# A change to a kernel

A Trainium2 kernel in raw Bass. Each change is traced through the code before it is run; then its result is given, and at the end why.

## The inputs

From the reference program:

~~~python
kernel_name = 'mk_seq_postln_d1_jaxref_r8_c61703'
_drawn_inputs = setup_inputs
def setup_inputs(seed: int=0):
    np.random.seed(seed)
    _w = jnp.asarray
    def _L0_attn_setup():
        import jax, jax.numpy as jnp
        import numpy as np
        D_MODEL = 256
        N_HEADS = 16
        HEAD_DIM = D_MODEL // N_HEADS
        ROPE_THETA = 10000.0
        BATCH = 2
        SEQ_LEN = 256
        def _apply_rope(x):
            S = x.shape[2]
            inv_freq = 1.0 / ROPE_THETA ** (jnp.arange(0, HEAD_DIM, 2, dtype=jnp.float32) / HEAD_DIM)
            t = jnp.arange(S, dtype=jnp.float32)
            freqs = jnp.outer(t, inv_freq)
            cos = jnp.cos(freqs)
            sin = jnp.sin(freqs)
            x1 = x[..., 0::2]
            x2 = x[..., 1::2]
            rot = jnp.stack([x1 * cos - x2 * sin, x1 * sin + x2 * cos], axis=-1)
            return rot.reshape(x.shape)
        key = jax.random.key(seed)
        ks = jax.random.split(key, 5)
        scale = 1.0 / np.sqrt(D_MODEL)
        x = jax.random.normal(ks[0], (BATCH, SEQ_LEN, D_MODEL), dtype=jnp.float32)
        Wq = jax.random.normal(ks[1], (D_MODEL, D_MODEL), dtype=jnp.float32) * scale
        Wk = jax.random.normal(ks[2], (D_MODEL, D_MODEL), dtype=jnp.float32) * scale
        Wv = jax.random.normal(ks[3], (D_MODEL, D_MODEL), dtype=jnp.float32) * scale
        Wo = jax.random.normal(ks[4], (D_MODEL, D_MODEL), dtype=jnp.float32) * scale
        return {'x': x, 'Wq': Wq, 'Wk': Wk, 'Wv': Wv, 'Wo': Wo}
    _L0_attn_in = _L0_attn_setup()
    def _L0_ffn_setup():
        import jax, jax.numpy as jnp
        import numpy as np
        def _sparsify_2to4(h):
            B, S, I = h.shape
            g = h.reshape(B, S, I // 4, 4)
            a = jnp.abs(g)
            _, idx = jax.lax.top_k(a, 2)
            pos = jnp.arange(4)
            mask = (pos == idx[..., 0:1]) | (pos == idx[..., 1:2])
            return (g * mask.astype(g.dtype)).reshape(B, S, I)
        key = jax.random.key(seed)
        k1, k2, k3, k4 = jax.random.split(key, 4)
        B, S, H, I = (4, 256, 256, 1024)
        x = jax.random.normal(k1, (B, S, H), dtype=jnp.float32)
        w_gate = jax.random.normal(k2, (H, I), dtype=jnp.float32) / np.sqrt(H)
        w_up = jax.random.normal(k3, (H, I), dtype=jnp.float32) / np.sqrt(H)
        w_down = jax.random.normal(k4, (I, H), dtype=jnp.float32) / np.sqrt(I)
        return {'x': x, 'w_gate': w_gate, 'w_up': w_up, 'w_down': w_down}
    _L0_ffn_in = _L0_ffn_setup()
    _d = {'L0_attn_x': _L0_attn_in['x'], 'L0_attn_Wq': _L0_attn_in['Wq'], 'L0_attn_Wk': _L0_attn_in['Wk'], 'L0_attn_Wv': _L0_attn_in['Wv'], 'L0_attn_Wo': _L0_attn_in['Wo'], 'L0_ffn_w_gate': _L0_ffn_in['w_gate'], 'L0_ffn_w_up': _L0_ffn_in['w_up'], 'L0_ffn_w_down': _L0_ffn_in['w_down']}
    _x0 = _d['L0_attn_x']
    _d['L0_attn_x'] = jax.random.normal(jax.random.fold_in(jax.random.key(seed), 1), (8, 512, 256), dtype=_x0.dtype)
    del _x0
    return _d
def setup_inputs(seed=0):
    import zlib
    import numpy as np
    out = dict(_drawn_inputs(seed))
    spreads = {}
    factors = {}
    for name, (base, spread) in spreads.items():
        noise = np.random.default_rng([zlib.crc32(name.encode()), seed]).standard_normal(out[name].shape)
        drawn = base * np.exp(spread * noise) if base else spread * noise
        out[name] = jnp.asarray(drawn.astype(out[name].dtype))
    for name, factor in factors.items():
        out[name] = (out[name] * factor).astype(out[name].dtype)
    return out
~~~

## The kernel

This version passes the check below. Parts that the changes do not touch are left out, as marked.

~~~python
import itertools
from contextlib import ExitStack
import concourse.bass as bass
from concourse import mybir
f32 = mybir.dt.float32
f32r = mybir.dt.float32r
bf16 = mybir.dt.bfloat16
ALU = mybir.AluOpType
ACT = mybir.ActivationFunctionType
AX = mybir.AxisListType
P = 128
B, S, D = 8, 512, 256
H, DH = 16, 16
I = 1024
NT = S // P
NC = D // P
HH = H // 2
EPS = 1e-5
# ... lines 19 to 21 left out
ROWS = 64
# ... lines 23 to 65 left out
TILE_AT = [(part, k, at) for (k, part), at in zip(itertools.product(range(8), range(2)),
# ... lines 67 to 96 left out
class Shared:
    def __init__(self, nc, ctx):
        def sb(name, shape, dt=f32):
            return ctx.enter_context(nc.sbuf_tensor(name, shape, dt))
        def sem(name):
            return ctx.enter_context(nc.semaphore(name))
# ... lines 103 to 111 left out
        self.y_sb = sb("y_sb", [P, NT, D])
# ... lines 113 to 115 left out
        self.xh = [sb(f"xh{i}", [P, NC, S], f32r) for i in range(2)]
        self.xl = [sb(f"xl{i}", [P, NC, S], f32r) for i in range(2)]
# ... lines 118 to 124 left out
        self.pv_ps = ctx.enter_context(nc.psum_tensor("pv_ps", [P, S], f32))
        self.mi_ps = [ctx.enter_context(nc.psum_tensor(f"mi_ps{i}", [P, S], f32)) for i in range(3)]
# ... lines 127 to 129 left out
        self.mag = [self.part_h[:].bitcast(f32), self.prob13[:]]
        halves = self.oT_sb0[:].rearrange("p g n -> p (g n)").bitcast(bf16).rearrange("p (a k n) -> p a k n", a=2, n=S)
        self.c_x, self.c_yz = halves[:, 0], halves[:, 1]
# ... lines 133 to 139 left out
        self.xt_l = sem("xt_l")
        self.g_done = sem("g_done")
        self.u_done = sem("u_done")
        self.silu_s = sem("silu_s")
        self.h_s = sem("h_s")
        self.mag_s = sem("mag_s")
        self.cmp_s = sem("cmp_s")
        self.hm_hs = sem("hm_hs")
        self.hm_ls = [sem(f"hm_ls{a}") for a in range(HALVES)]
# ... lines 149 to 154 left out
        down = [t[:].rearrange("p a n -> p (a n)") for t in (self.xT_sb, self.qk_raw)]
        return [gate, up, *down]
    def compare_firsts(self, a, tok):
        nc, m, cmp_s = self.nc, self.mag[a][:, :, tok], self.cmp_s
        nc.vector.tensor_tensor(self.c_x[:, 0:4:2, tok], m[:, 0:4:2], m[:, 1:4:2], ALU.is_ge).then_inc(cmp_s, 1)
        nc.vector.tensor_tensor(self.c_yz[:, 0:2, tok], m[:, 0:2], m[:, 2:4], ALU.is_ge).then_inc(cmp_s, 1)
    def compare_rest(self, dve, a, tok, base):
        nc, m, c_x, cmp_s = self.nc, self.mag[a][:, :, tok], self.c_x, self.cmp_s
        nc.vector.tensor_tensor(self.c_yz[:, 2:4, tok], m[:, 0:2], m[:, 3:1:-1], ALU.is_ge).then_inc(cmp_s, 1)
        dve.wait_ge(cmp_s, base + 1)
        nc.vector.tensor_scalar(c_x[:, 1, tok], c_x[:, 0, tok], 1.0, None, ALU.add).then_inc(cmp_s, 1)
        nc.vector.tensor_scalar(c_x[:, 3, tok], c_x[:, 2, tok], -1.0, 1.0, ALU.mult, ALU.add).then_inc(cmp_s, 1)
        dve.wait_ge(cmp_s, base + 4)
        nc.vector.tensor_scalar(c_x[:, 0, tok], c_x[:, 0, tok], -1.0, 2.0, ALU.mult, ALU.add).then_inc(cmp_s, 1)
    def count_and_keep(self, dve, tok, base):
        nc, c_x, c_yz, c_st, cmp_s = self.nc, self.c_x, self.c_yz, self.c_st, self.cmp_s
        dve.wait_ge(cmp_s, base + 3)
        nc.vector.tensor_tensor(c_st[:, 0:2, tok], c_yz[:, 0:2, tok], c_yz[:, 2:4, tok], ALU.add).then_inc(cmp_s, 1)
        nc.vector.tensor_tensor(c_st[:, 2:4, tok], c_yz[:, 0:2, tok], c_yz[:, 3:1:-1, tok], ALU.add).then_inc(cmp_s, 1)
        dve.wait_ge(cmp_s, base + 8)
        nc.vector.tensor_tensor(c_yz[:, 0:2, tok], c_st[:, 0:2, tok], c_x[:, 0:2, tok], ALU.is_ge).then_inc(cmp_s, 1)
        nc.vector.tensor_tensor(c_yz[:, 2:4, tok], c_x[:, 2:4, tok], c_st[:, 2:4, tok], ALU.is_ge).then_inc(cmp_s, 1)
    def compare(self, dve, b, a, q):
        nc, h, c_yz, cmp_s = self.nc, self.h[a], self.c_yz, self.cmp_s
        base = CMP * (HALVES * b + a)
        tok = slice(0, S)
        if q == 0:
            dve.wait_ge(self.mag_s, NK * b + 4 * a + 4)
            if not (isinstance(b, int) and b == 0 and a == 0):
                dve.wait_ge(cmp_s, base)
            self.compare_firsts(a, tok)
        elif q == 1:
            self.compare_rest(dve, a, tok, base)
        elif q == 2:
            self.count_and_keep(dve, tok, base)
        else:
            dve.wait_ge(cmp_s, base + 10)
            for r in range(2):
                nc.vector.tensor_tensor(h[:, 2 * r:2 * r + 2, :], h[:, 2 * r:2 * r + 2, :],
                                        c_yz[:, 2 * r:2 * r + 2, :], ALU.mult).then_inc(cmp_s, 1)
def attention_phase(nc, x, xT, wqkvT, woT, cos, sin, ffn_weights, q_parts, k_parts, x1, shared):
    ctx = ExitStack()
    with ctx:
        def sb(name, shape, dt=f32):
            return ctx.enter_context(nc.sbuf_tensor(name, shape, dt))
        def sem(name):
            return ctx.enter_context(nc.semaphore(name))
# ... lines 202 to 210 left out
        mhalf = sb("mhalf", [P, NT])
        low_row = sb("low_row", [P, 2])
        xT_sb = shared.xT_sb
        xh, xl = shared.xh, shared.xl
# ... lines 215 to 234 left out
        y_sb = shared.y_sb
        stats = sb("stats", [P, NT, 6])
        meanvar = sb("meanvar", [P, NT, 2])
        vare = sb("vare", [P, NT])
        rstd = sb("rstd", [P, NT])
        mrstd = sb("mrstd", [P, NT])
        mx_ps, ex_ps = shared.mx_ps, shared.ex_ps
        pv_ps, mi_ps = shared.pv_ps, shared.mi_ps
# ... lines 243 to 277 left out
        stat = sem("stat")
        mv = sem("mv")
        rs = sem("rs")
        ln = sem("ln")
# ... lines 282 to 364 left out
        def _(sp):
# ... lines 366 to 380 left out
            def spill_part(b, i):
                a, odd = divmod(i, 2)
                dst = (q_parts, k_parts)[a][b % 2]
                high, low = [DH * e + DH // 2 * odd for e in ((1, 0), (0, 1))[a]]
# ... lines 385 to 454 left out
        def _(pool):
# ... lines 456 to 462 left out
            for hp in range(2):
# ... lines 464 to 469 left out
                nc.gpsimd.affine_select(out=half_id[rows], in_=half_id[rows], compare_op=ALU.not_equal, fill=1.0,
                                        base=0, pattern=[[ROWS, 2], [-1, P]], channel_multiplier=1).then_inc(idb_s, 1)
# ... lines 472 to 537 left out
        def _(act):
# ... lines 539 to 547 left out
            def ev_qk(b, t):
# ... lines 549 to 555 left out
                nc.scalar.activation(qk_raw[:, t % 2, :], bank_of("QK", b, t)[:], ACT.Copy,
                                     scale=0.25 if b > 0 and t < 2 else 1.0).then_inc(evacuated("QK", b, t), 1)
# ... lines 558 to 603 left out
            def spill_first_high(i):
                a, odd = divmod(i, 2)
                high = DH * (1, 0)[a] + DH // 2 * odd
# ... lines 607 to 634 left out
            def apply_norm(b, u):
                act.wait_ge(rs, LN_PER * (b + 1))
                for t in (2 * u, 2 * u + 1):
                    nc.scalar.activation(y_sb[:, t, :], y_sb[:, t, :], ACT.Identity, bias=mrstd[:, t:t + 1],
                                         scale=rstd[:, t:t + 1]).then_inc(ln, 1)
# ... lines 640 to 684 left out
            for g in range(G_FROM, G_TO):
# ... lines 686 to 698 left out
                for n in last_at(g - 1, [at for _, _, at in TILE_AT]):
                    part, k, _ = TILE_AT[n]
# ... lines 701 to 718 left out
        def _(dve):
# ... lines 720 to 809 left out
            def split_ffn_weight(n):
                j, w, a = n // 4, n // 2 % 2, n % 2
                part, c = divmod(j, NC)
                pair = (shared.gate, shared.up)[w]
                high, low = [pair[:, i, c, 4 * a:4 * a + 4, :] for i in range(2)]
# ... lines 815 to 826 left out
                nc.vector.tensor_tensor(shared.x1l[i // NC][:, i % NC, :], bank_of("X", B - 1, i)[:],
                                        shared.x1h[i // NC][:, i % NC, :].bitcast(f32),
                                        ALU.subtract).then_inc(evacuated("X", B - 1, i), 1)
# ... lines 830 to 857 left out
            for g in range(G_FROM, G_TO):
# ... lines 859 to 884 left out
                for n in last_at(g - 1, [at for _, _, at in TILE_AT]):
                    part, k, _ = TILE_AT[n]
# ... lines 887 to 896 left out
        def _(pe):
# ... lines 898 to 902 left out
            def three_terms(out, lh, ll, rh, rl):
                terms = [(a, r, c) for c in range(NC) for a, r in ((lh, rh), (lh, rl), (ll, rh))]
# ... lines 905 to 907 left out
            def project_qk(b, t):
# ... lines 909 to 913 left out
                tok, par = slice(P * t, P * t + P), b % 2
# ... lines 915 to 923 left out
            def project_v(b, t):
# ... lines 925 to 927 left out
                tok, par = slice(P * t, P * t + P), b % 2
# ... lines 929 to 968 left out
            def output_product(b, u):
# ... lines 970 to 975 left out
                for v in range(2):
                    tok = slice(P * (2 * u + v), P * (2 * u + v) + P)
# ... lines 978 to 980 left out
            def max_masks(b, f):
# ... lines 982 to 985 left out
                first, step = {Q3: (3, 1), Q02: (0, 3), Q1: (1, 2)}[kind]
# ... lines 987 to 1071 left out
            def first_tile(part, k):
# ... lines 1073 to 1083 left out
                terms = [(hl, x, c) for c in range(NC) for hl, x in ((0, shared.x1h), (0, shared.x1l), (1, shared.x1h))]
# ... lines 1085 to 1088 left out
            def other(op, b, i):
# ... lines 1090 to 1101 left out
                elif op == "X":
# ... lines 1103 to 1119 left out
            for g in range(G_FROM, G_TO):
                b, f = divmod(g - FILL_AT, SLOTS)
# ... lines 1122 to 1126 left out
                for j in range(NG):
                    if (b := batch_at(g, 5 * j + PV_FIRST_AT)) is not None:
                        pv_first(b, j)
                    if (b := batch_at(g, 5 * j + PV_REST_AT)) is not None:
                        pv_rest(b, j)
                for op, b, i in misc_at(g):
                    other(op, b, i)
                for n in last_at(g, [at for _, _, at in TILE_AT]):
                    part, k, _ = TILE_AT[n]
                    first_tile(part, k)
NK = I // P
HALVES = NK // 4
CMP = 12
HIGHS = 2 * HALVES
LN_STEPS = 4
# ... lines 1142 to 1147 stand in the diff
        def sb(name, shape, dt=f32):
            return ctx.enter_context(nc.sbuf_tensor(name, shape, dt))
        def sem(name):
            return ctx.enter_context(nc.semaphore(name))
        def ps(name, shape):
            return ctx.enter_context(nc.psum_tensor(name, shape, f32))
        wg_h, wg_l, wu_h, wu_l = [pair[:, part] for pair in (shared.gate, shared.up) for part in range(2)]
        wd_h, wd_l = [sb(n, [P, NK, D], f32r) for n in ("wd_h", "wd_l")]
        ident = shared.ident
        xr = shared.xr()
        xh, xl = shared.x1h, shared.x1l
        h = shared.h
        g_sb = sb("g_sb", [P, 2, S])
        y_sb = [shared.xT_sb[:].rearrange("p c (t d) -> p (c t) d", d=D), shared.y_sb[:]]
        mhalf = sb("mhalf2", [P, NT])
        vare = sb("vare2", [P, NT])
        mag = shared.mag
        hm_h = [shared.hm_h0, sb("hm_h1", [P, NK, S], f32r)]
        hm_l = [shared.hm_l0, sb("hm_l1", [P, NK, S], f32r)]
        stats = sb("stats2", [P, NT, 6])
        meanvar = [sb(f"meanvar2_{i}", [P, NT, 2]) for i in range(2)]
# ... lines 1169 to 1175 stand in the diff
        const_s = sem("f_const")
        xr_in = shared.xr_in
        y_in = sem("y_in")
        xt_done = shared.xt_done
        xt_h = shared.xt_h
        xt_l = shared.xt_l
        g_done = shared.g_done
        u_done = shared.u_done
        silu_s = shared.silu_s
        h_s = shared.h_s
        mag_s = shared.mag_s
        cmp_s = shared.cmp_s
        hm_hs = shared.hm_hs
        hm_ls = shared.hm_ls
        x1_res, x1_stat, x1_mv, x1_rs, x1_ln = [sem(f"f_x1_{n}") for n in ("res", "stat", "mv", "rs", "ln")]
        d_done = sem("d_done")
        res = sem("f_res")
        stat = sem("f_stat")
        mv = sem("f_mv")
# ... lines 1195 to 1206 stand in the diff
            def load_xr(b):
                sp.wait_ge(xt_done, NC * b)
                sp.dma_start(xr, x1[b].rearrange("(t p) d -> p t d", p=P)).then_inc(xr_in, 16)
            def load_y(b, par):
                sp.dma_start(y_sb[par], x1[b].rearrange("(t p) d -> p t d", p=P)).then_inc(y_in, 16)
            def iteration(b, par, X=True, Dn=True):
                if Dn and not (isinstance(b, int) and b == B - 1):
                    sp.wait_ge(y_in, 16 * (b + 1))
                    load_y(b + 1, 1 - par)
# ... lines 1216 to 1228 stand in the diff
            sp.wait_ge(x1_ln, NT)
            sp.dma_start(x1[B - 1].rearrange("(t p) d -> p t d", p=P), shared.y_sb[:]).then_inc(shared.x1_out, 16)
            sp.wait_ge(shared.x1_out, 16 * B)
            with sp.Fori(0, 2) as i:
# ... lines 1233 to 1240 stand in the diff
            pool.wait_ge(const_s, 1)
            def low_hm(b, par):
                pool.wait_ge(hm_hs, HIGHS * b + 2)
                nc.gpsimd.tensor_tensor(hm_l[par][:, 0:4, :], h[0][:], hm_h[par][:, 0:4, :].bitcast(f32),
                                        ALU.subtract).then_inc(hm_ls[0], 1)
            def deviation(b, par):
                wait_apart(pool, spare_pool, mv, NT * (b + 1))
                nc.gpsimd.tensor_scalar(vare[:], meanvar[par][:, :, 1], EPS, None, ALU.add).then_inc(rs, 1)
                wait_apart(pool, spare_pool, rs, LN_STEPS * b + 1)
                nc.gpsimd.tensor_tensor(rstd[par][:], vare[:], mhalf[:], ALU.pow).then_inc(rs, 1)
                wait_apart(pool, spare_pool, rs, LN_STEPS * b + 2)
                nc.gpsimd.tensor_tensor(mrstd[par][:], meanvar[par][:, :, 0], rstd[par][:], ALU.mult).then_inc(rs, 1)
                wait_apart(pool, spare_pool, rs, LN_STEPS * b + 3)
                nc.gpsimd.tensor_scalar(mrstd[par][:], mrstd[par][:], -1.0, None, ALU.mult).then_inc(rs, 1)
            pool.wait_ge(x1_mv, NT)
            nc.gpsimd.tensor_scalar(vare[:], meanvar[1][:, :, 1], EPS, None, ALU.add).then_inc(x1_rs, 1)
            pool.wait_ge(x1_rs, 1)
            nc.gpsimd.tensor_tensor(rstd[1][:], vare[:], mhalf[:], ALU.pow).then_inc(x1_rs, 1)
            pool.wait_ge(x1_rs, 2)
            nc.gpsimd.tensor_tensor(mrstd[1][:], meanvar[1][:, :, 0], rstd[1][:], ALU.mult).then_inc(x1_rs, 1)
            pool.wait_ge(x1_rs, 3)
            nc.gpsimd.tensor_scalar(mrstd[1][:], mrstd[1][:], -1.0, None, ALU.mult).then_inc(x1_rs, 1)
            with pool.Fori(0, 3) as i:
                low_hm(2 * i + 1, 1)
# ... lines 1265 to 1273 stand in the diff
            def high_down(a):
                nc.scalar.activation(wd_h[:, 4 * a:4 * a + 4, :].rearrange("p k d -> p (k d)"), raw[2 + a],
                                     ACT.Copy).then_inc(w_high, 1)
            def high_x(b, c, par):
                act.wait_ge(xt_done, NC * b + c + 1)
                nc.scalar.activation(xh[par][:, c, :], x_ps[:], ACT.Copy).then_inc(xt_h, 1)
            def silu(b, k):
                act.wait_ge(g_done, NK * b + k + 1)
                if not (isinstance(b, int) and b == 0 and k < 2):
                    act.wait_ge(h_s, NK * b + k - 1)
                nc.scalar.activation(g_sb[:, k % 2, :], g_ps[k % 2], ACT.Silu).then_inc(silu_s, 1)
            def magnitude(b, k):
                a = k // 4
                act.wait_ge(h_s, NK * b + k + 1)
                if k % 4 == 0 and not (isinstance(b, int) and b == 0):
                    act.wait_ge(cmp_s, CMP * (HALVES * (b - 1) + a) + 3)
                nc.scalar.activation(mag[a][:, k % 4, :], h[a][:, k % 4, :], ACT.Abs).then_inc(mag_s, 1)
            def high_hm(b, a, par):
                for r in range(2):
# ... lines 1293 to 1303 stand in the diff
                    nc.scalar.activation(y_sb[par][:, t, :], y_sb[par][:, t, :], ACT.Identity, bias=mrstd[par][:, t:t + 1],
                                         scale=rstd[par][:, t:t + 1]).then_inc(ln, 1)
            def apply_last_norm():
                y = shared.y_sb
                act.wait_ge(x1_rs, 4)
                for t in range(NT):
                    nc.scalar.activation(y[:, t, :], y[:, t, :], ACT.Identity, bias=mrstd[1][:, t:t + 1],
                                         scale=rstd[1][:, t:t + 1]).then_inc(x1_ln, 1)
            def iteration(b, par, G=True, X=True, Dn=True, norm=True):
                if G:
                    for k in range(NK):
                        silu(b + 1, k)
                        if k > 0:
                            magnitude(b + 1, k - 1)
                        if not norm and k in (1, 2):
                            high_down(k - 1)
                        if not norm and k == 6:
                            apply_last_norm()
                        if norm and k == 2:
                            apply_norm(b - 1, 1 - par)
                        if X and k in XT_AFTER:
                            high_x(b + 2, XT_AFTER[k], par)
                        if k == 3 and Dn:
                            high_hm(b, 1, par)
# ... lines 1328 to 1344 stand in the diff
            def last_residual():
                y = shared.y_sb
                dve.wait_ge(shared.x_in, 16 * B)
                for u in range(2):
                    half = y[:, 2 * u:2 * u + 2, :]
                    nc.vector.tensor_tensor(half, last_wo[u][:].rearrange("p (t d) -> p t d", t=2), half,
                                            ALU.add).then_inc(x1_res, 1)
                for t in range(NT):
                    dve.wait_ge(x1_res, t // 2 + 1)
                    nc.vector.bn_stats(stats[:, t, :], y[:, t, :]).then_inc(x1_stat, 1)
                for t in range(NT):
                    dve.wait_ge(x1_stat, t + 1)
                    nc.vector.bn_aggr(meanvar[1][:, t, :], stats[:, t, :]).then_inc(x1_mv, 1)
            def low_down(a):
                dve.wait_ge(w_high, 1 + a)
                nc.vector.tensor_tensor(wd_l[:, 4 * a:4 * a + 4, :].rearrange("p k d -> p (k d)"), raw[2 + a],
                                        wd_h[:, 4 * a:4 * a + 4, :].rearrange("p k d -> p (k d)").bitcast(f32),
                                        ALU.subtract).then_inc(w_low, 1)
            def low_x(b, c, par):
                dve.wait_ge(xt_h, NC * b + c + 1)
                nc.vector.tensor_tensor(xl[par][:, c, :], x_ps[:], xh[par][:, c, :].bitcast(f32),
                                        ALU.subtract).then_inc(xt_l, 1)
            def product(b, k):
                dve.wait_ge(silu_s, NK * b + k + 1)
                dve.wait_ge(u_done, NK * b + k + 1)
                if k % 4 == 0 and not (isinstance(b, int) and b == 0):
# ... lines 1371 to 1392 stand in the diff
                    dve.wait_ge(hm_hs, HIGHS * b + 3 + r)
                    nc.vector.tensor_tensor(hm_l[par][:, k:k + 2, :], h[1][:, 2 * r:2 * r + 2, :],
                                            hm_h[par][:, k:k + 2, :].bitcast(f32), ALU.subtract).then_inc(hm_ls[1], 1)
            def residual(b, t, par):
# ... lines 1397 to 1403 stand in the diff
            def mean_and_variance(b, par):
                for n in range(NT):
                    wait_apart(dve, spare_dve, stat, NT * b + n + 1)
                    nc.vector.bn_aggr(meanvar[par][:, n, :], stats[:, n, :]).then_inc(mv, 1)
            def residual_and_statistics(b, t, par):
                residual(b, t, par)
                if t:
                    statistics(b, t - 1, par)
# ... lines 1412 to 1421 stand in the diff
                        if k == 4 and Dn:
                            low_hm(b, par)
                        product(b + 1, k)
                        if isinstance(b, int) and b == 0 and k in (1, 2):
                            low_down(k - 1)
                        if isinstance(b, int) and b == 0 and k == 3:
                            last_residual()
                        if X and k in XT_AFTER:
                            low_x(b + 2, XT_AFTER[k], par)
                        if k < 3 and Dn:
                            shared.compare(dve, b, 1, k + 1)
                        if k >= 4:
                            shared.compare(dve, b + 1, 0, k - 4)
# ... lines 1435 to 1458 stand in the diff
                first = isinstance(b, int) and b == 0 and k < 2
                if k == 0:
                    pe.wait_ge(xt_l, NC * (b + 1))
                for dst, wh, wl, read, inc in ((g_ps, wg_h, wg_l, silu_s, g_done), (u_ps, wu_h, wu_l, h_s, u_done)):
                    if not first:
                        pe.wait_ge(read, NK * b + k - 1)
                    n = 0
                    for c in range(NC):
                        for w, xx in ((wh, xh), (wh, xl), (wl, xh)):
                            last = nc.tensor.matmul(dst[k % 2], w[:, c, k, :], xx[par][:, c, :],
# ... lines 1469 to 1497 stand in the diff
                    pe.wait_ge(w_low, 2)
                    for a in range(HALVES):
                        pe.wait_ge(hm_ls[a], (1 + a) * (b + 1))
                if t >= 2:
                    pe.wait_ge(res, NT * b + t - 1)
                tok = slice(P * t, P * t + P)
                n = 0
                for k in range(NK):
                    for hm, w in ((hm_h, wd_h), (hm_h, wd_l), (hm_l, wd_h)):
                        last = nc.tensor.matmul(d_ps[t % 2][:, 0:D], hm[par][:, k, tok], w[:, k, :],
                                                start=n == 0, stop=n == 3 * NK - 1)
                        n += 1
                last.then_inc(d_done, 1)
            def transpose_x(b, c):
                if c == 0:
                    pe.wait_ge(xr_in, 16 * (b + 1))
                pe.wait_ge(xt_l, NC * b + c)
                for t in range(NT):
                    last = nc.tensor.transpose(x_ps[:, P * t:P * t + P], xr[:, t, P * c:P * c + P], ident[:])
                last.then_inc(xt_done, 1)
            def iteration(b, par, G=True, X=True, Dn=True):
                if G:
                    for k in range(NK):
                        project(b + 1, k, 1 - par)
                        if X and k in XT_AFTER:
                            transpose_x(b + 2, XT_AFTER[k])
# ... lines 1524 to 1536 stand in the diff
    x1 = nc.dram_tensor("x1", (B, S, D), f32, kind="Internal").ap()
    gate, up = [w.rearrange("(c p) i -> p c i", p=P) for w in (wg, wu)]
    down = wd.rearrange("(a p j) d -> a p (j d)", a=HALVES, j=4)
    with ExitStack() as ctx:
        shared = Shared(nc, ctx)
        attention_phase(nc, x, xT, wqkvT, woT, cos, sin, [gate, up, *(down[a] for a in range(HALVES))],
                        q_parts, k_parts, x1, shared)
        ffn_phase(nc, x1, out, shared)
def kernel(**inputs):
# ... lines 1546 to 1567 left out
    out = nc.dram_tensor("out", (B, S, D), f32, kind="ExternalOutput").ap()
# ... lines 1569 to 1571 left out
~~~

## The check

Each version is built for the chip and then run in the instruction-level simulator with its race detector on. The run must end, and the outputs must be finite and agree with the reference within bounds. A version can fail by a data race, a semaphore race, a deadlock, NaN or inf, wrong values, a read of memory that it has not written, or a refusal by the build. The simulator fills memory that was never written with NaN and refuses most reads of bytes that still belong to an earlier tile.

## Change 1, to the kernel above

~~~diff
--- before.py
+++ after.py
@@ -1142,6 +1142,13 @@
 LAST_CMP = 11
 DOWN_AFTER = {5: (0,), 6: (1,), 7: (2, 3)}
 XT_AFTER = {1: 0, 5: 1}
+HALF = S // 2
+LAST_STEPS = [(u, 4 * a + j) for a in range(HALVES) for u in range(2) for j in range(4)]
+LAST_COMPARE_AFTER = {8: (0, 0), 9: (0, 1), 10: (1, 0), 11: (1, 1), 13: (2, 0), 14: (2, 1)}
+LEFT_COMPARE_AFTER = {0: 1, 2: 2, 4: 3}
+LEFT_HIGH_AFTER, LEFT_LOW_AFTER = 6, 7
+LEFT_DOWN_AFTER = {10: (0,), 12: (1,), 15: (2, 3)}
+LEFT_RESIDUAL_AFTER = {12: 0, 14: 1}
 def ffn_phase(nc, x1, out, shared):
     ctx = ExitStack()
     with ctx:
@@ -1169,7 +1176,7 @@
         rstd = [sb(f"rstd2_{i}", [P, NT]) for i in range(2)]
         mrstd = [sb(f"mrstd{i}", [P, NT]) for i in range(2)]
         g_ps, u_ps = [[banks[:, i, :] for banks in (shared.mx_ps, shared.ex_ps)] for i in range(2)]
-        d_ps, x_ps = shared.mi_ps[0:2], shared.pv_ps
+        d_ps, x_ps, e_ps = shared.mi_ps[0:2], shared.pv_ps, shared.mi_ps[2]
         last_wo = [shared.mi_ps[USES["Wo", B - 1, u][0]] for u in range(2)]
         w_high = sem("f_w_high")
         w_low = sem("f_w_low")
@@ -1195,12 +1202,13 @@
         rs = sem("f_rs")
         ln = sem("f_ln")
         y_out = sem("y_out")
+        last_g, last_u, last_silu, last_h, last_mag, last_high, last_low0, last_low1, last_down, last_res, last_stat, last_mv, last_rs, last_ln = [
+            sem(f"last_{n}") for n in ("g", "u", "silu", "h", "mag", "high", "low0", "low1", "down", "res", "stat", "mv", "rs", "ln")]
         ln_dve = sem("f_ln_dve")
         spare_pool, spare_dve, spare_sp = sem("f_spare_pool"), sem("f_spare_dve"), sem("f_spare_sp")
-        def down_bank(b, t):
-            if isinstance(b, int) and b == B - 1:
-                return (g_ps[0], g_ps[1], u_ps[0], u_ps[1])[t]
-            return d_ps[t % 2][:]
+        def last_down_bank(t):
+            return (e_ps[:, 0:D], e_ps[:, D:], g_ps[0][:, 0:D], g_ps[1][:, 0:D])[t]
+        last_meanvar, last_rstd, last_mrstd = meanvar[1], rstd[1], mrstd[1]
         block = ctx.enter_context(nc.Block())
         @block.sync
         def _(sp):
@@ -1216,13 +1224,17 @@
                 if X:
                     load_xr(b + 3)
                 if Dn:
-                    if isinstance(b, int) and b == B - 1:
-                        sp.wait_ge(ln, NT * b + 2)
-                        sp.wait_ge(ln_dve, 2)
-                    else:
-                        sp.wait_ge(ln, NT * (b + 1))
+                    sp.wait_ge(ln, NT * (b + 1))
                     sp.dma_start(out[b].rearrange("(t p) d -> p t d", p=P), y_sb[par]).then_inc(y_out, 16)
                     wait_apart(sp, spare_sp, y_out, 16 * (b + 1))
+            def store_last():
+                for u in range(2):
+                    sp.wait_ge(last_ln, 2 if u == 0 else 3)
+                    if u:
+                        sp.wait_ge(ln_dve, 1)
+                    sp.dma_start(out[B - 1, HALF * u:HALF * u + HALF].rearrange("(t p) d -> p t d", p=P),
+                                 y_sb[1][:, 2 * u:2 * u + 2, :]).then_inc(y_out, 16)
+                sp.wait_ge(y_out, 16 * (B + 1))
             load_xr(2)
             sp.wait_ge(w_low, 2)
             load_y(0, 0)
@@ -1233,8 +1245,9 @@
                 iteration(2 * i, 0)
                 iteration(2 * i + 1, 1)
             iteration(4, 0)
-            for b in range(5, B):
+            for b in range(5, B - 1):
                 iteration(b, b % 2, X=False)
+            store_last()
         @block.gpsimd
         def _(pool):
             nc.gpsimd.memset(mhalf[:], -0.5).then_inc(const_s, 1)
@@ -1265,9 +1278,23 @@
                 deviation(2 * i, 0)
                 low_hm(2 * i + 2, 0)
                 deviation(2 * i + 1, 1)
-            low_hm(7, 1)
+            for u in range(2):
+                tok = slice(HALF * u, HALF * u + HALF)
+                pool.wait_ge(last_high, u + 1)
+                nc.gpsimd.tensor_tensor(hm_l[1][:, 0:4, tok], h[0][:, :, tok], hm_h[1][:, 0:4, tok].bitcast(f32),
+                                        ALU.subtract).then_inc(last_low0, 1)
             deviation(6, 0)
-            deviation(7, 1)
+            for u in range(2):
+                tiles = slice(2 * u, 2 * u + 2)
+                pool.wait_ge(last_mv, 2 * u + 2)
+                nc.gpsimd.tensor_scalar(vare[:, tiles], last_meanvar[:, tiles, 1], EPS, None, ALU.add).then_inc(last_rs, 1)
+                pool.wait_ge(last_rs, LN_STEPS * u + 1)
+                nc.gpsimd.tensor_tensor(last_rstd[:, tiles], vare[:, tiles], mhalf[:, tiles], ALU.pow).then_inc(last_rs, 1)
+                pool.wait_ge(last_rs, LN_STEPS * u + 2)
+                nc.gpsimd.tensor_tensor(last_mrstd[:, tiles], last_meanvar[:, tiles, 0], last_rstd[:, tiles],
+                                        ALU.mult).then_inc(last_rs, 1)
+                pool.wait_ge(last_rs, LN_STEPS * u + 3)
+                nc.gpsimd.tensor_scalar(last_mrstd[:, tiles], last_mrstd[:, tiles], -1.0, None, ALU.mult).then_inc(last_rs, 1)
         @block.scalar
         def _(act):
             raw = shared.raw_weights()
@@ -1293,11 +1320,47 @@
                     act.wait_ge(cmp_s, CMP * (HALVES * b + a) + 11 + r)
                     nc.scalar.activation(hm_h[par][:, 4 * a + 2 * r:4 * a + 2 * r + 2, :], h[a][:, 2 * r:2 * r + 2, :],
                                          ACT.Copy).then_inc(hm_hs, 1)
-            def last_high_hm(b, par):
-                for u in range(2):
-                    tok = slice(D * u, D * u + D)
-                    act.wait_ge(cmp_s, CMP * (HALVES * b + 1) + LAST_CMP * (u + 1))
-                    nc.scalar.activation(hm_h[par][:, 4:NK, tok], h[1][:, :, tok], ACT.Copy).then_inc(hm_hs, 1)
+            def last_tile(n):
+                act.wait_ge(last_g, n + 1)
+                if n < 2:
+                    act.wait_ge(h_s, NK * (B - 1) + n - 1)
+                else:
+                    act.wait_ge(last_h, n - 1)
+                nc.scalar.activation(g_sb[:, n % 2, 0:HALF], g_ps[n % 2][:, 0:HALF], ACT.Silu).then_inc(last_silu, 1)
+            def last_magnitude(n):
+                u, k = LAST_STEPS[n]
+                a, tok = k // 4, slice(HALF * u, HALF * u + HALF)
+                act.wait_ge(last_h, n + 1)
+                if u == 0 and k % 4 == 0:
+                    act.wait_ge(cmp_s, CMP * (HALVES * (B - 2) + a) + 3)
+                nc.scalar.activation(mag[a][:, k % 4, tok], h[a][:, k % 4, tok], ACT.Abs).then_inc(last_mag, 1)
+            def last_high_hm(i):
+                a, u = divmod(i, 2)
+                tok = slice(HALF * u, HALF * u + HALF)
+                act.wait_ge(cmp_s, CMP * HALVES * (B - 1) + LAST_CMP * (i + 1))
+                nc.scalar.activation(hm_h[1][:, 4 * a:4 * a + 4, tok], h[a][:, :, tok], ACT.Copy).then_inc(last_high, 1)
+            def last_apply_norm(u, tiles):
+                act.wait_ge(last_rs, LN_STEPS * (u + 1))
+                for t in tiles:
+                    nc.scalar.activation(y_sb[1][:, t, :], y_sb[1][:, t, :], ACT.Identity, bias=last_mrstd[:, t:t + 1],
+                                         scale=last_rstd[:, t:t + 1]).then_inc(last_ln, 1)
+            def last_batch():
+                for n in range(2 * NK):
+                    last_tile(n)
+                    if n > 0:
+                        last_magnitude(n - 1)
+                    if n == 4:
+                        apply_norm(5, 1)
+                    if n == LEFT_HIGH_AFTER:
+                        high_hm(B - 2, 1, 0)
+                    for i in range(3):
+                        if n - 1 in LAST_COMPARE_AFTER and LAST_COMPARE_AFTER[n - 1] == (i, 1):
+                            last_high_hm(i)
+                last_magnitude(2 * NK - 1)
+                last_high_hm(3)
+                last_apply_norm(0, (0, 1))
+                apply_norm(B - 2, 0)
+                last_apply_norm(1, (2,))
             def apply_norm(b, par, tiles=range(NT)):
                 act.wait_ge(rs, LN_STEPS * (b + 1))
                 for t in tiles:
@@ -1328,17 +1391,12 @@
                         if k == 7:
                             magnitude(b + 1, 7)
                             high_hm(b + 1, 0, 1 - par)
-                else:
-                    last_high_hm(b, par)
-                    apply_norm(b - 1, 1 - par)
             iteration(0, 0, norm=False)
             with act.Fori(0, 2) as i:
                 iteration(2 * i + 1, 1)
                 iteration(2 * i + 2, 0)
             iteration(5, 1)
-            iteration(6, 0, X=False)
-            iteration(7, 1, G=False, X=False)
-            apply_norm(7, 1, range(0, NT, 2))
+            last_batch()
         @block.vector
         def _(dve):
             raw = shared.raw_weights()
@@ -1371,22 +1429,49 @@
                     dve.wait_ge(hm_ls[k // 4], (1 + k // 4) * b)
                 nc.vector.tensor_tensor(h[k // 4][:, k % 4, :], u_ps[k % 2], g_sb[:, k % 2, :],
                                         ALU.mult).then_inc(h_s, 1)
-            def last_compare(b, u):
-                base = CMP * (HALVES * b + 1) + LAST_CMP * u
-                tok = slice(D * u, D * u + D)
-                if u == 0:
-                    dve.wait_ge(mag_s, NK * (b + 1))
-                dve.wait_ge(cmp_s, base)
-                shared.compare_firsts(1, tok)
-                shared.compare_rest(dve, 1, tok, base)
-                shared.count_and_keep(dve, tok, base)
-                dve.wait_ge(cmp_s, base + 10)
-                nc.vector.tensor_tensor(h[1][:, :, tok], h[1][:, :, tok], shared.c_yz[:, :, tok], ALU.mult).then_inc(cmp_s, 1)
-            def last_low_hm(b, par, u):
-                tok = slice(D * u, D * u + D)
-                dve.wait_ge(hm_hs, HIGHS * b + 3 + u)
-                nc.vector.tensor_tensor(hm_l[par][:, 4:NK, tok], h[1][:, :, tok],
-                                        hm_h[par][:, 4:NK, tok].bitcast(f32), ALU.subtract).then_inc(hm_ls[1], 1)
+            def last_product(n):
+                u, k = LAST_STEPS[n]
+                a, tok = k // 4, slice(HALF * u, HALF * u + HALF)
+                dve.wait_ge(last_silu, n + 1)
+                dve.wait_ge(last_u, n + 1)
+                if u == 0 and k % 4 == 0:
+                    dve.wait_ge(hm_ls[a], (1 + a) * (B - 1))
+                nc.vector.tensor_tensor(h[a][:, k % 4, tok], u_ps[n % 2][:, 0:HALF], g_sb[:, n % 2, 0:HALF],
+                                        ALU.mult).then_inc(last_h, 1)
+            def last_compare(i, part):
+                a, u = divmod(i, 2)
+                base = CMP * HALVES * (B - 1) + LAST_CMP * i
+                tok = slice(HALF * u, HALF * u + HALF)
+                if part == 0:
+                    dve.wait_ge(last_mag, 4 * (i + 1))
+                    dve.wait_ge(cmp_s, base)
+                    shared.compare_firsts(a, tok)
+                    shared.compare_rest(dve, a, tok, base)
+                else:
+                    shared.count_and_keep(dve, tok, base)
+                    dve.wait_ge(cmp_s, base + 10)
+                    nc.vector.tensor_tensor(h[a][:, :, tok], h[a][:, :, tok], shared.c_yz[:, :, tok],
+                                            ALU.mult).then_inc(cmp_s, 1)
+            def last_low_hm(i):
+                a, u = divmod(i, 2)
+                tok = slice(HALF * u, HALF * u + HALF)
+                dve.wait_ge(last_high, i + 1)
+                nc.vector.tensor_tensor(hm_l[1][:, 4 * a:4 * a + 4, tok], h[a][:, :, tok],
+                                        hm_h[1][:, 4 * a:4 * a + 4, tok].bitcast(f32),
+                                        ALU.subtract).then_inc(last_low1, 1)
+            def last_residual_and_statistics(u):
+                for t in (2 * u, 2 * u + 1):
+                    dve.wait_ge(last_down, t + 1)
+                    if t == 0:
+                        dve.wait_ge(y_in, 16 * B)
+                    nc.vector.tensor_tensor(y_sb[1][:, t, :], last_down_bank(t), y_sb[1][:, t, :],
+                                            ALU.add).then_inc(last_res, 1)
+                for t in (2 * u, 2 * u + 1):
+                    dve.wait_ge(last_res, t + 1)
+                    nc.vector.bn_stats(stats[:, t, :], y_sb[1][:, t, :]).then_inc(last_stat, 1)
+                for t in (2 * u, 2 * u + 1):
+                    dve.wait_ge(last_stat, t + 1)
+                    nc.vector.bn_aggr(last_meanvar[:, t, :], stats[:, t, :]).then_inc(last_mv, 1)
             def low_hm(b, par):
                 for r in range(2):
                     k = 4 + 2 * r
@@ -1397,7 +1482,7 @@
                 dve.wait_ge(d_done, NT * b + t + 1)
                 if t == 0:
                     dve.wait_ge(y_in, 16 * (b + 1))
-                nc.vector.tensor_tensor(y_sb[par][:, t, :], down_bank(b, t)[:, 0:D], y_sb[par][:, t, :], ALU.add).then_inc(res, 1)
+                nc.vector.tensor_tensor(y_sb[par][:, t, :], d_ps[t % 2][:, 0:D], y_sb[par][:, t, :], ALU.add).then_inc(res, 1)
             def statistics(b, t, par):
                 dve.wait_ge(res, NT * b + t + 1)
                 nc.vector.bn_stats(stats[:, t, :], y_sb[par][:, t, :]).then_inc(stat, 1)
@@ -1412,10 +1497,30 @@
                 if t == NT - 1:
                     statistics(b, t, par)
                     mean_and_variance(b, par)
-            def last_apply_norm(b, par, t):
-                dve.wait_ge(rs, LN_STEPS * b + 2)
-                nc.vector.tensor_scalar(y_sb[par][:, t, :], y_sb[par][:, t, :], meanvar[par][:, t, 0:1],
-                                        rstd[par][:, t:t + 1], ALU.subtract, ALU.mult).then_inc(ln_dve, 1)
+            def last_apply_norm(t):
+                dve.wait_ge(last_rs, LN_STEPS + 2)
+                nc.vector.tensor_scalar(y_sb[1][:, t, :], y_sb[1][:, t, :], last_meanvar[:, t, 0:1],
+                                        last_rstd[:, t:t + 1], ALU.subtract, ALU.mult).then_inc(ln_dve, 1)
+            def last_batch():
+                for n in range(2 * NK):
+                    if n == LEFT_LOW_AFTER:
+                        low_hm(B - 2, 0)
+                    last_product(n)
+                    if n in LEFT_COMPARE_AFTER:
+                        shared.compare(dve, B - 2, 1, LEFT_COMPARE_AFTER[n])
+                    if n in LAST_COMPARE_AFTER:
+                        last_compare(*LAST_COMPARE_AFTER[n])
+                    if n in LEFT_RESIDUAL_AFTER:
+                        residual_and_statistics(B - 2, LEFT_RESIDUAL_AFTER[n], 0)
+                for part in range(2):
+                    last_compare(3, part)
+                last_low_hm(2)
+                last_low_hm(3)
+                for t in (2, 3):
+                    residual_and_statistics(B - 2, t, 0)
+                for u in range(2):
+                    last_residual_and_statistics(u)
+                last_apply_norm(3)
             def iteration(b, par, G=True, X=True, Dn=True):
                 if G:
                     for k in range(NK):
@@ -1435,24 +1540,13 @@
                         if Dn and k in DOWN_AFTER:
                             for t in DOWN_AFTER[k]:
                                 residual_and_statistics(b, t, par)
-                    if not (isinstance(b, int) and b + 1 == B - 1):
-                        shared.compare(dve, b + 1, 1, 0)
-                else:
-                    last_compare(b, 0)
-                    last_compare(b, 1)
-                    for u in range(2):
-                        last_low_hm(b, par, u)
-                    for t in range(NT):
-                        residual_and_statistics(b, t, par)
-                    for t in range(1, NT, 2):
-                        last_apply_norm(b, par, t)
+                    shared.compare(dve, b + 1, 1, 0)
             iteration(0, 0)
             with dve.Fori(0, 2) as i:
                 iteration(2 * i + 1, 1)
                 iteration(2 * i + 2, 0)
             iteration(5, 1)
-            iteration(6, 0, X=False)
-            iteration(7, 1, G=False, X=False)
+            last_batch()
         @block.tensor
         def _(pe):
             def project(b, k, par):
@@ -1469,29 +1563,45 @@
                                                     start=n == 0, stop=n == 3 * NC - 1)
                             n += 1
                     last.then_inc(inc, 1)
-            def down_last(b, par):
-                def terms(tiles, ks, pairs, first=False, last=False):
-                    for t in tiles:
-                        tok = slice(P * t, P * t + P)
-                        todo = [(hm, w, k) for k in ks for hm, w in pairs]
-                        for n, (hm, w, k) in enumerate(todo):
-                            product = nc.tensor.matmul(down_bank(b, t)[:, 0:D], hm[par][:, k, tok], w[:, k, :],
-                                                       start=first and n == 0, stop=last and n == len(todo) - 1)
-                        if last:
-                            product.then_inc(d_done, 1)
-                high = ((hm_h, wd_h), (hm_h, wd_l))
-                low = ((hm_l, wd_h),)
-                pe.wait_ge(h_s, NK * (b + 1))
-                pe.wait_ge(hm_hs, HIGHS * b + 2)
-                terms(range(NT), range(4), high, first=True)
-                pe.wait_ge(hm_ls[0], b + 1)
-                terms(range(NT), range(4), low)
-                for u in range(2):
-                    tiles = (2 * u, 2 * u + 1)
-                    pe.wait_ge(hm_hs, HIGHS * b + 3 + u)
-                    terms(tiles, range(4, NK), high)
-                    pe.wait_ge(hm_ls[1], 2 * b + 1 + u)
-                    terms(tiles, range(4, NK), low, last=True)
+            def project_last(n):
+                u, k = LAST_STEPS[n]
+                tok = slice(HALF * u, HALF * u + HALF)
+                if n == 0:
+                    pe.wait_ge(xt_l, NC * B)
+                for dst, wh, wl, batch_read, read, inc in ((g_ps, wg_h, wg_l, silu_s, last_silu, last_g),
+                                                           (u_ps, wu_h, wu_l, h_s, last_h, last_u)):
+                    if n < 2:
+                        pe.wait_ge(batch_read, NK * (B - 1) + n - 1)
+                    else:
+                        pe.wait_ge(read, n - 1)
+                    terms = [(w, xx, c) for c in range(NC) for w, xx in ((wh, xh), (wh, xl), (wl, xh))]
+                    for m, (w, xx, c) in enumerate(terms):
+                        last = nc.tensor.matmul(dst[n % 2][:, 0:HALF], w[:, c, k, :], xx[1][:, c, tok], start=m == 0,
+                                                stop=m == len(terms) - 1)
+                    last.then_inc(inc, 1)
+            def down_last(t):
+                tok, u = slice(P * t, P * t + P), t // 2
+                todo = []
+                for a in range(HALVES):
+                    todo += [(hm_h, w, k, ("high", a)) for k in range(4 * a, 4 * a + 4) for w in (wd_h, wd_l)]
+                    todo += [(hm_l, wd_h, k, ("low", a)) for k in range(4 * a, 4 * a + 4)]
+                for n, (hm, w, k, (what, a)) in enumerate(todo):
+                    if k == 4 * a and (what == "low" or w is wd_h):
+                        if what == "high":
+                            pe.wait_ge(last_high, 2 * a + u + 1)
+                        else:
+                            pe.wait_ge((last_low0, last_low1)[a], u + 1)
+                    last = nc.tensor.matmul(last_down_bank(t), hm[1][:, k, tok], w[:, k, :], start=n == 0,
+                                            stop=n == len(todo) - 1)
+                last.then_inc(last_down, 1)
+            def last_batch():
+                for n in range(2 * NK):
+                    project_last(n)
+                    for t in LEFT_DOWN_AFTER.get(n, ()):
+                        down(B - 2, t, 0)
+                pe.wait_ge(last_silu, 2 * NK)
+                for t in range(NT):
+                    down_last(t)
             def down(b, t, par):
                 if t == 0:
                     pe.wait_ge(x1_res, 2)
@@ -1524,13 +1634,10 @@
                         if Dn and k in DOWN_AFTER:
                             for t in DOWN_AFTER[k]:
                                 down(b, t, par)
-                else:
-                    down_last(b, par)
             with pe.Fori(0, 3) as i:
                 iteration(2 * i, 0)
                 iteration(2 * i + 1, 1)
-            iteration(6, 0, X=False)
-            iteration(7, 1, G=False, X=False)
+            last_batch()
 def build(nc, x, xT, wqkvT, woT, wg, wu, wd, cos, sin, out):
     q_parts = nc.dram_tensor("q_parts", (2, H, 2 * DH, S), f32, kind="Internal").ap()
     k_parts = nc.dram_tensor("k_parts", (2, H, 2 * DH, S), f32, kind="Internal").ap()
~~~

### Trace

1. Hunks in order.
   - Constants: HALF=256, LAST_STEPS with 16 half-width steps, and the schedule tables.
   - Banks: `e_ps = shared.mi_ps[2]`.
   - 14 `last_*` semaphores. `last_down_bank` replaces `down_bank`. `last_meanvar`, `last_rstd` and `last_mrstd` alias index 1.
   - sync: `store_last` on y_out, loop to B-1.
   - gpsimd: hm_l[1] halves into last_low0, and a split deviation into last_rs.
   - scalar: `last_batch` on g_sb, mag, hm_h[1], y_sb[1].
   - vector: `last_product`, `last_compare`, `last_low_hm`, last residuals, and the left-over work of batch 6.
   - tensor: `project_last`, `down_last`, and `down(6, t, 0)`.

2. Steps. n=0..3 is (u0, k0-3), n=4..7 is (u1, k0-3), n=8..11 is (u0, k4-7), n=12..15 is (u1, k4-7).
   - PE n=0 waits silu_s and h_s ≥ 55, and n=1 waits 56. Batch 6 ends at 56, and count 55 is k=6, the previous user of bank 0.
   - n=2 waits last_silu ≥ 1 and last_h ≥ 1; n=15 waits 14. Each is the previous reader of the same parity.
   - Silu n=0 waits h_s ≥ 55, which frees g_sb slot 0. `pe.wait_ge(xt_l, NC * B)` is 16, reached by low_x for batch 7 in iteration(5). These close.

3. Are the cmp_s counts right? Batch 6 half 1 has q=0 at the end of iteration(5), and q=1,2,3 at n=0,2,4. It increments 2+4+4+2=12, reaching 168 = CMP*HALVES*(B-1). Each last compare adds 2+4+4+1=11. `last_high_hm(i)` waits 168+11(i+1), which is the mask multiply. This closes.

4. Can the compares deadlock?
   - Part 0 of compare 0 is at DVE n=8 and needs last_mag 4; ACT issues magnitude(3) after tile 4.
   - Compare 1 at n=10 needs 8, issued after tile 8. Compare 2 at n=13 needs 12, issued after tile 12.
   - Compare 3, after n=15, needs 16, from `last_magnitude(2 * NK - 1)`. Before it ACT waits only for compare 2, done at n=14.
   - ACT issues last_high_hm(0,1,2) at n=10,12,15, after compares at DVE n=9,11,14. No cycle.

5. Left-over of batch 6.
   - high_hm(6,1,0) at ACT n=6 waits cmp_s 167 and 168, issued at DVE n=4. DVE low_hm(6,0) at n=7 waits hm_hs 27 and 28.
   - Tile 6 needs last_h ≥ 5, and magnitude(5) needs 6, both before DVE n=7.
   - last_product at n=0 waits hm_ls[0] ≥ 7 and at n=8 waits hm_ls[1] ≥ 14; low_hm(6) supplies both.
   - PE down(6,0) after n=10 and down(6,1) after n=12 match DVE residuals after 12 and 14. down(6,2) and down(6,3) after n=15 wait res 25 and 26, already issued. This closes.

6. Overwrites of mag and hm_h[1].
   - `last_magnitude` waits cmp_s 144+3 for a=0 and 156+3 for a=1. The third increment is the last comparison that reads mag.
   - hm_h[1] is first written at ACT n=10, after last_g ≥ 11. PE issued project_last(10) after down(5), and the Trainium skill (TensorE) says matmuls start and complete in program order.
   - hm_l[1] on Pool follows last_high, hence the same chain. This closes.

7. Normalisation and store.
   - Pool u=0 waits last_mv 2, then last_rs 1,2,3; u=1 waits last_mv 4, then 5,6,7. ACT waits 4 and 8. DVE waits LN_STEPS+2=6, after the u=1 pow.
   - meanvar[1] of batch 5 is consumed before apply_norm(5,1) at ACT n=4, and later ACT increments reach DVE before it rewrites that buffer.
   - DVE uses (y-mean)*rstd on tile 3. ACT gives last_ln 2 for tiles 0,1 and 3 with tile 2. Sync waits 2, then 3 and ln_dve 1.
   - y_out ends at 7+2=9 increments of 16, equal to 16*(B+1). load_y(7,1) is issued in sync iteration(6), after out[5] was awaited. This closes.

8. Does `store_last` block? Sync first waits ln 28 for out[6]. ACT applies norm 6 after last_apply_norm(0), which needs last_rs 4. Pool reaches that after deviation(6,0), and DVE does all batch 6 residuals first. No cycle.

9. Down product of the last batch. Tile t waits last_high 1+u for a=0 and 3+u for a=1, then last_low0 and last_low1 ≥ u+1. Increments arrive in those orders: high i=0..3, Pool u=0,1, DVE i=2,3. Values and accumulation order are sound. For g_ps[0] and g_ps[1], `pe.wait_ge(last_silu, 2 * NK)` has all Silu reads done.

10. Which banks do the tiles take? `(e_ps[:, 0:D], e_ps[:, D:], g_ps[0][:, 0:D], g_ps[1][:, 0:D])[t]`. D=256 fp32 is 1024 bytes, so tiles 0 and 1 are the halves of one 2 KiB bank, mi_ps[2], on all 128 partitions. The removed code gave four banks to four tiles. Tile 1's `start=n == 0` clears written bits of the whole bank, but tile 0's group is complete and data bytes stay, so the values survive.

11. Is tile 0's read ordered against tile 1's writes? DVE for t=0 does `dve.wait_ge(last_down, t + 1)`, i.e. ≥ 1, then reads e_ps[:, 0:D]. PE increments last_down to 1 and goes on to down_last(1), whose waits are last_high 1 and 3, last_low0 1, last_low1 1. All were already met for tile 0, so PE runs 24 matmuls into e_ps[:, D:] at once. No wait on last_res exists on PE, and DVE does not wait for last_down 2 before that read. Nothing orders them.

12. Could time separate them? After last_low_hm(2), DVE still has last_low_hm(3), two batch 6 residuals, three bn_stats and four bn_aggr. PE has four matmuls of tile 0 and 24 of tile 1. The two spans are of similar size, and only chance keeps them apart. The Trainium skill (PSUM) says a TensorE write and a VectorE read of one bank and quadrant collide even at disjoint columns, and that the guard must go by bank. The printed batch code follows that: `d_ps[t % 2]` alternates banks, with a res wait before reuse.

13. Other places. Tile 2 read against tile 3 write is g_ps[0] against g_ps[1], that is mx_ps and ex_ps, different banks. No SBUF buffer is added. Operands are legal: Pool touches only SBUF, and DVE has one PSUM input in each of last_product and the residual.

14. Weighing. Counts, deadlock and values all close. What remains is the unordered PE write and DVE read in bank mi_ps[2], present in the ordering on every schedule. It would go unreported only if the detector compares bytes rather than banks. The forecast is a PSUM bank conflict, reported as a data race.

Verdict before the run: it fails with a data race (chance of passing: 27 in 100).

### Result

The version failed with a data race.

~~~text
PsumBankConflict: PSUM bank conflict (core 0): DVE READ(mi_ps2) and the earlier PE WRITE(mi_ps2) both use PSUM bank 7, partitions 0-31, and nothing orders them: the earlier instruction is PE instruction #4736 and engine DVE is only synchronized with PE instructions through #4712.
Prior Instruction I-9479 :  PE Matmult out=[dt.float32@mi_ps2_set+256:[[512, 128], [1, 256]]] in=[dt.float32r@wd_h_set+1792:[[2048, 128], [1, 256]], dt.float32r@hm_l1_set+3712:[[4096, 128], [1, 128]]] start_tensor_calc=False stop_tensor_calc=True tile_size=(128, 128) tile_position=(0, 0)  update:S[last_down]++1
Current Instruction I-8542 : DVE TensorTensor wait:S[y_in]>=128 out=[dt.float32@y_sb_set:[[1024, 128], [1, 256]]] in=[dt.float32@mi_ps2_set:[[512, 128], [1, 256]], dt.float32@y_sb_set:[[1024, 128], [1, 256]]] op=AluOpType.add  update:S[last_res]++1
~~~

## Trying a fix

Step 11 found it. PE #4736 is the final matmul of tile 1, writing `mi_ps2_set+256`, while the DVE add for tile 0 reads columns 0-255 of bank 7 and knows PE only through #4712, 24 matmuls earlier. Tile 1 needs its own free bank: `x_ps`, whose readers finished at `xt_l` 16.

~~~diff
--- before.py
+++ after.py
@@ -1208,5 +1208,5 @@
         spare_pool, spare_dve, spare_sp = sem("f_spare_pool"), sem("f_spare_dve"), sem("f_spare_sp")
         def last_down_bank(t):
-            return (e_ps[:, 0:D], e_ps[:, D:], g_ps[0][:, 0:D], g_ps[1][:, 0:D])[t]
+            return (e_ps[:, 0:D], x_ps[:, 0:D], g_ps[0][:, 0:D], g_ps[1][:, 0:D])[t]
         last_meanvar, last_rstd, last_mrstd = meanvar[1], rstd[1], mrstd[1]
         block = ctx.enter_context(nc.Block())
~~~

The four tiles now take four banks, each written once, so no DVE read shares a bank with a later PE write. `x_ps` is free: `low_x` waits for `high_x` through `xt_h`, and PE waits for `xt_l` 16 before the first `project_last`. No semaphore count, PSUM total or wait changes. The remaining risk is a second fault later in the batch, such as in the split normalisation or the store; none shows in a recount. Chance of passing: 89 in 100.

The patched version passed the check.

The run confirms that giving tile 1 the bank `x_ps` cures the conflict; the patched version was not run on a chip. It adds no wait and keeps tile 1's matmuls free to overlap tile 0's read. It gives up only packing both tiles into `e_ps`, whose second half stays unused. The forecast's "each written once" is wrong: each bank takes one tile through 24 matmuls, and `project_last` wrote the `g_ps` banks earlier. Its "no DVE read shares a bank with a later PE write" is too broad as well: `low_x` reads `x_ps` on DVE before tile 1's matmuls write it, and that pair is ordered by the wait for `xt_l` 16. That the attention phase is done with `pv_ps`, the tensor behind `x_ps`, rests on left-out lines and on the passed run.

## Why change 1 failed

The rule that decides the case is to guard PSUM by bank and quadrant rather than by address. Before the change, `down_bank` gave the four tiles of the last batch the banks `g_ps[0]`, `g_ps[1]`, `u_ps[0]` and `u_ps[1]`, so a count of one tile was enough.

A chip would be exposed too: the Trainium skill (PSUM), which states the rule, reports that a TensorE write overlapping a VectorE read on one bank and quadrant raised `PSUM_COLLISION`, disjoint columns included, and that colliding reads mostly got wrong data.

The trace in hindsight. Steps 10 and 11 decided it: one bank for tiles 0 and 1, and a wait that leaves tile 1's matmuls free.

The comparison of spans in step 12 ("of similar size") was a guess at timing, and the finding does not need it.

Step 14 left open whether the detector goes by bytes or banks; the result settles that it goes by bank. The patched version supports the closing of the counts and deadlock questions in steps 2 to 9, in the simulator only.

To carry over. When a change packs two matmul output tiles into one PSUM bank on the same quadrants, check that the first tile's read, by VectorE or ScalarE, waits for the second tile's last matmul, or that the second tile's matmuls wait for that read. A count of the first tile alone does not order its read against the second tile's matmuls in that bank and quadrant. Moving one tile to a bank whose last reader is already ordered before the matmuls is a repair that needs no new wait.
